# A change to a kernel

A Trainium2 kernel in raw Bass. Each change is traced through the code before it is run; then its result is given, and at the end why.

## The inputs

From the reference program:

~~~python
kernel_name = 'mk_recurrent_d4_jaxref_r8_5c59cd'
~~~

The reference program's inputs, by name, type and shape:

~~~text
L0_attn_resid_pre: float32 [4, 512, 128]
L0_attn_W_Q: float32 [16, 128, 64]
L0_attn_b_Q: float32 [16, 64]
L0_attn_W_K: float32 [16, 128, 64]
L0_attn_b_K: float32 [16, 64]
L0_attn_W_V: float32 [16, 128, 64]
L0_attn_b_V: float32 [16, 64]
L0_attn_W_O: float32 [16, 64, 128]
L0_attn_b_O: float32 [128]
L0_attn_ln1_w: float32 [128]
L0_attn_ln1_b: float32 [128]
L0_attn_ln2_w: float32 [128]
L0_attn_ln2_b: float32 [128]
L0_ffn_Wr: float32 [128, 16]
L0_ffn_br: float32 [16]
L0_ffn_W1: float32 [16, 128, 128]
L0_ffn_b1: float32 [16, 128]
L0_ffn_g1: float32 [16, 128]
L0_ffn_be1: float32 [16, 128]
L0_ffn_W2: float32 [16, 128, 128]
L0_ffn_b2: float32 [16, 128]
L1_attn_Wq: float32 [128, 32]
L1_attn_Wk: float32 [128, 32]
L1_attn_Wvdown: float32 [128, 32]
L1_attn_Wvup: float32 [32, 128]
L1_ffn_router_w: float32 [128, 8]
L1_ffn_router_b: float32 [8]
L1_ffn_expert_w: float32 [8, 128, 128]
L1_ffn_expert_b: float32 [8, 128]
L2_attn_W_in: float32 [512, 128]
L2_attn_conv_w: float32 [256, 1, 3]
L2_attn_conv_b: float32 [256]
L2_attn_W_x: float32 [96, 256]
L2_attn_W_dt: float32 [256, 64]
L2_attn_b_dt: float32 [256]
L2_attn_A_log: float32 [256, 16]
L2_attn_D_param: float32 [256]
L2_attn_W_out: float32 [128, 256]
L2_attn_gamma: float32 [128]
L2_attn_beta: float32 [128]
L2_ffn_rw1: float32 [128, 128]
L2_ffn_rb1: float32 [128]
L2_ffn_rw2: float32 [128, 8]
L2_ffn_rb2: float32 [8]
L2_ffn_we1: float32 [8, 128, 512]
L2_ffn_be1: float32 [8, 512]
L2_ffn_we2: float32 [8, 512, 128]
L2_ffn_be2: float32 [8, 128]
L3_attn_M_init: float32 [128, 128]
L3_attn_eta_w: float32 [128]
L3_attn_eta_b: float32 [1]
L3_attn_alpha_w: float32 [128]
L3_attn_alpha_b: float32 [1]
L3_attn_gate_w: float32 [128]
L3_attn_gate_b: float32 [1]
L3_attn_vg_w1: float32 [128, 128]
L3_attn_vg_w2: float32 [128, 128]
L3_ffn_router_w: float32 [8, 128]
L3_ffn_w_fc: float32 [8, 512, 128]
L3_ffn_w_proj: float32 [8, 128, 512]
L3_ffn_shared_fc: float32 [512, 128]
L3_ffn_shared_proj: float32 [128, 512]
~~~

## The kernel

This version passes the check below. Parts that the changes do not touch are left out, as marked.

~~~python
from contextlib import ExitStack
import concourse.bass as bass
from concourse import mybir
F32 = mybir.dt.float32
F32R = mybir.dt.float32r
U32 = mybir.dt.uint32
I32 = mybir.dt.int32
ALU = mybir.AluOpType
ACT = mybir.ActivationFunctionType
AX = mybir.AxisListType
P = 128
D = 128
B, S = 4, 512
T = S // P
# ... lines 15 to 17 left out
def build(nc, I, out):
    ctx = ExitStack()
    with ctx:
        def sb(name, shape, dt=F32, c=ctx, side="left"):
            return c.enter_context(nc.sbuf_tensor(name, shape, dt, side=side, allow_name_mangling=True))
        def sbr(name, shape, dt=F32, c=None):
            return sb(name, shape, dt, c, "right")
# ... lines 25 to 28 left out
            def link(ins):
                n[0] += 1
                ins.then_inc(chain, 1)
                eng.wait_ge(chain, n[0])
            return link
        PS = ctx.enter_context(nc.psum_tensor("banks", [P, 8, 512], F32))
        ident = sb("ident", [P, P])
# ... lines 36 to 86 left out
        Dp = sb("Dp", [P, 2])
        WoutT = sb("WoutT", [P, 2, D])
        gamma = sb("gamma", [P, D])
        beta = sb("beta", [P, D])
# ... lines 91 to 94 left out
        be1f = sb("be1f", [P, 8, 4])
# ... lines 96 to 127 left out
            return ap.rearrange("(p a) -> p a", a=1)
        def bcast(ap, n):
# ... lines 130 to 136 stand in the diff
        SLU = sb("SLU", [P, 2 * B * T], U32)
        WK0 = sb("WK0", [P, 2, B * T])
        XN = sb("XN", [P, T, D])
        XNT = sb("XNT", [P, S])
        SA = sb("SA", [P, T, D])
        stats = sb("stats", [P, T, 6])
        mv = sb("mv", [P, T, 2])
        rstd = sb("rstd", [P, T])
# ... lines 145 to 336 left out
        flat = "p t d -> p (t d)"
        def norm_pool(plink, var, rs):
            plink(nc.gpsimd.tensor_scalar(rs, var, EPS, None, ALU.add))
            return nc.gpsimd.tensor_tensor(rs, rs, neg_half[:, 0:rs.shape[1]], ALU.pow)
# ... lines 341 to 347 left out
        def norm_apply(dst, src, done=None):
            for t in range(T):
                last = nc.vector.tensor_scalar(dst[:, t, :], src[:, t, :], mv[:, t, 0:1], rstd[:, t:t + 1],
                                               ALU.subtract, ALU.mult)
                if done is not None:
                    last.then_inc(done, 1)
            return last
# ... lines 355 to 359 left out
        def mm(o, l, r, start=True, stop=True):
            return nc.tensor.matmul(o, l, r, start=start, stop=stop)
        lsems = []
        scope = [ExitStack()]
        def lsem(name):
            h = scope[0].enter_context(nc.semaphore(name))
            lsems.append(h)
            return h
# ... lines 368 to 470 left out
        def layer0():
            dv, pl = lsem("a0_dve_steps"), lsem("a0_pool_steps")
            var, rs1, rs2, xn, x1 = (lsem(f"a0_{k}") for k in ("var", "rstd", "rstd_again", "xn", "xn_again"))
# ... lines 474 to 476 left out
            sc, nm, ex, rc, pn = (lsem(f"a0_{k}") for k in ("scores", "neg_max", "exps", "inv_sums", "probs"))
            trA, trB, ptA, ptB = lsem("a0_trA"), lsem("a0_trB"), lsem("a0_ptA"), lsem("a0_ptB")
            pv, zs, cc, tz = lsem("a0_pv"), lsem("a0_z_stored"), lsem("a0_tail_shares"), lsem("a0_zeroed")
            sa, var2, rs3, sn, s_done = (lsem(f"a0_{k}") for k in ("attn_out", "var_out", "rstd_out", "norm_out", "attn_done"))
            shifted, expd, oh, sl, el = (lsem(f"f0_{k}") for k in ("shifted", "expd", "one_hots", "slots", "experts"))
# ... lines 482 to 488 left out
            NP = 8
# ... lines 490 to 492 left out
            NT = B * T
            NS = (2 * B * S + E * (P - 1)) // P
            NF = (NS + 3) // 4
# ... lines 496 to 540 left out
            with ExitStack() as c:
# ... lines 542 to 544 left out
                rb = sbr("rb", [P, NT], c=c)
# ... lines 546 to 552 left out
                NM = sbr("NM", [P, NG, 2], c=c)
                L = sbr("L", [P, NG, 2], c=c)
                R = sbr("R", [P, NG, 2], c=c)
# ... lines 556 to 566 left out
                mv2 = sbr("mv2", [P, T, 2], c=c)
# ... lines 568 to 591 left out
                GB = sbr("GB0", [P, 2, 4 * NF], c=c)
# ... lines 593 to 614 left out
                with nc.Block() as block:
# ... lines 616 to 891 left out
                    def _(act):
# ... lines 893 to 926 left out
                        def ffn_step(g):
# ... lines 928 to 933 left out
                            if 0 <= u < NF:
# ... lines 935 to 937 left out
                                for i in range(4):
                                    a = 4 * u + i
                                    last = nc.scalar.activation(GT[:, u % 2, i, :], four(4 + u % 2)[:, i, :], ACT.Gelu,
                                                                bias=GB[:, 1, a:a + 1], scale=GB[:, 0, a:a + 1])
# ... lines 942 to 984 left out
                    def _(v):
# ... lines 986 to 1061 left out
                        def row_max(n):
                            t = n % T
                            more = int(t < T - 1)
# ... lines 1065 to 1249 left out
        def layer1(b):
            X = X4[:, b, :, :]
            dv, pl = lsem("a1_dve_steps"), lsem("a1_pool_steps")
            var, rs, xn, xt, xts = (lsem(f"a1_{k}") for k in ("var", "rstd", "xn", "xT", "xT_stored"))
            qk, qks, vp, vs, sc = (lsem(f"a1_{k}") for k in ("qk", "qk_stored", "v", "v_stored", "scores"))
            sm, fi, fd, nm, ex, inv = (lsem(f"a1_{k}") for k in ("masked", "fills", "filled", "neg_max", "exps", "inv_sums"))
            tr, pt, pv, so = (lsem(f"a1_{k}") for k in ("transposes", "pT", "pv", "s_stored"))
            r = {k: lsem(f"f1_{k}") for k in ("logits", "shifted", "expd", "weights", "wT", "wT_stored", "bias")}
            yp, ad, gt = (lsem(f"f1_{k}") for k in ("outs", "added", "gate"))
            yg = s_back[min(b + 1, B - 1)]
            ya, gn, wt, wts, wo = (lsem(f"f1_next_{k}") for k in ("added", "gate", "choices_turned", "choices_stored", "biases"))
            NE = 8
            SCALE = 32.0 ** -0.5
            with ExitStack() as c:
# ... lines 1264 to 1269 left out
                NM = sbr("NM1", [P, T], c=c)
                MX = sbr("MX1", [P, T], c=c)
                L = sbr("L1", [P, T], c=c)
                R = sbr("R1", [P, T], c=c)
                ACC = sbr("ACC1", [P, T, D], c=c)
                GS = sbr("GS1", [P, T, D], c=c)
                YG = XN4[:, 0:2, :, :]
                YC = XN4[:, 2, :, :]
                with nc.Block() as block:
                    @block.gpsimd
                    def _(g):
                        plink = linker(g, pl)
# ... lines 1282 to 1348 left out
                    def _(act):
# ... lines 1350 to 1358 left out
                        def store_s(t):
                            act.wait_ge(pv, t + 1)
                            act.wait_ge(inv, t + 1)
                            nc.scalar.activation(SA[:, t, :], PS[:, 4 + t, 0:P], ACT.Copy,
                                                 scale=R[:, t:t + 1]).then_inc(so, 1)
# ... lines 1364 to 1381 left out
                        act.wait_ge(ad, NE)
                        nc.scalar.activation(GS[:, :, :], ACC[:, :, :], ACT.Silu).then_inc(gt, 1)
                        if b + 1 < B:
                            act.wait_ge(ya, 1)
                            nc.scalar.activation(YC[:, :, :], YC[:, :, :], ACT.Silu).then_inc(gn, 1)
                    @block.vector
                    def _(v):
                        link = linker(v, dv)
                        norm_stats(link, X).then_inc(var, 1)
                        v.wait_ge(rs, 1)
# ... lines 1392 to 1407 left out
                        shifted_logits(link, logit_rows(0, NE), br1, NE).then_inc(r["shifted"], 1)
# ... lines 1409 to 1411 left out
                        route_top(link, NE, 1, False).then_inc(r["weights"], 1)
                        row_max(2)
                        row_max(3)
                        v.wait_ge(r["bias"], 2)
                        for e in range(NE):
# ... lines 1417 to 1423 left out
                            if e < T:
                                v.wait_ge(ex, e + 1)
                                nc.vector.reciprocal(R[:, e:e + 1], L[:, e:e + 1]).then_inc(inv, 1)
                        if b + 1 < B:
                            v.wait_ge(wo, 1)
                            weigh_rows(v, link, b + 1, YG, YC, yg, 0).then_inc(ya, 1)
                        v.wait_ge(gt, 1)
                        v.wait_ge(so, T)
                        gate_and_add(link, GS[:, :, :], SA[:, :, :], X, X)
                        if b + 1 < B:
                            v.wait_ge(gn, 1)
                            gate_and_add(link, YC[:, :, :], SA4[:, b + 1, :, :], X4[:, b + 1, :, :], X4[:, b + 1, :, :])
# ... lines 1436 to 1450 stand in the diff
            NK = B * NS
            LAST = NK - 1
# ... lines 1453 to 1455 left out
            front_order = {4: (("xnt",),), 5: (("r1",),), 6: (("logits",),), 7: (("c", 0), ("c", 1)), 8: (("dbc",),),
# ... lines 1457 to 1459 left out
                    use(key[0], 0, *key[1:])
            spare_at = {}
# ... lines 1462 to 1471 stand in the diff
                    keys.append(("z", b, n - 12))
                for key in keys:
                    use(*key)
                spare_at[k] = keys
            use("wo", B - 1)
            def read(*key):
                return uses[key] + 1
            with ExitStack() as c:
                XM = sbr("XM", [P, 2, S], c=c)
# ... lines 1481 to 1504 stand in the diff
                with nc.Block() as block:
# ... lines 1506 to 1594 stand in the diff
                        def spare(key):
                            kind, b = key[0], key[1]
                            i = uses[key]
                            if i:
                                pe.wait_ge(m0, i)
                            o = PS[:, 0, :]
                            xt = XT[:, b % 2, 1:S + 1]
                            if kind == "xnt":
                                for t in range(T):
                                    pe.wait_ge(xn, b * T + t + 1)
# ... lines 1605 to 1607 left out
                            elif kind == "logits":
                                pe.wait_ge(m0, read("r1", b))
                                for t in range(T):
                                    last = mm(o[:, t * NE:(t + 1) * NE], H1[:, t * P:(t + 1) * P], rw2[:, 0:NE])
                            elif kind == "c":
# ... lines 1613 to 1619 stand in the diff
                                for m in range(2):
                                    last = mm(o[0:96, :], WxT[:, m, :], XM[:, m, :], start=m == 0, stop=m == 1)
                            elif kind == "dt":
                                last = mm(o, WdtT[0:96, key[2], :], DBC)
                            elif kind == "wT":
                                pe.wait_ge(wgs, b + 1)
                                for t in range(T):
                                    last = nc.tensor.transpose(o[0:NE, t * P:(t + 1) * P], WG2[:, b % 2, t, :], ident[:, :])
                            elif kind == "bias":
                                for t in range(T):
                                    last = mm(o[:, t * P:(t + 1) * P], WGT[0:NE, t * P:(t + 1) * P], be2f[0:NE, :])
# ... lines 1631 to 1637 stand in the diff
                                                  start=m == 0, stop=m == 1)
                            last.then_inc(mp, 1)
# ... lines 1640 to 1650 stand in the diff
                            pe.wait_ge(hs, g + 1)
                            if i == 0 and j >= 2:
                                pe.wait_ge(ad, j - 1)
                            for t in range(T):
# ... lines 1655 to 1671 stand in the diff
                        spare(("logits", 0))
                        spare(("c", 0, 0))
# ... lines 1674 to 1676 left out
                        spare(("dbc", 0))
                        hidden(2)
# ... lines 1679 to 1690 stand in the diff
                                if 2 * k + 4 + i < 4 * NE * B:
# ... lines 1692 to 1714 stand in the diff
                            act.wait_ge(mp, read("dbc", b))
                            nc.scalar.activation(DBC, PS[0:96, 0, :], ACT.Copy).then_inc(m0, 1)
                        def dt_parts(b, m):
                            act.wait_ge(mp, read("dt", b, m))
# ... lines 1719 to 1721 left out
                            nc.scalar.activation(E[:, m, :], o, ACT.Abs, bias=bdt[:, m:m + 1]).then_inc(m0, 1)
                        def dt_exp(b):
                            act.wait_ge(m0, read("dt", b, 1))
                            nc.scalar.activation(E, E, ACT.Exp, scale=-1.0).then_inc(dte, 1)
                            act.wait_ge(shifted, b + 1)
                            nc.scalar.activation(PR[:, :, 0:NE], PR[:, :, 0:NE], ACT.Exp).then_inc(expd, 1)
                        def dt_log(b):
                            act.wait_ge(cor, b + 1)
                            nc.scalar.activation(E, E, ACT.Ln, bias=1.0).then_inc(dtl, 1)
                        def z_silu(b, m):
                            act.wait_ge(mp, read("z", b, m))
                            nc.scalar.activation(ZS[:, m, :], o, ACT.Silu).then_inc(m0, 1)
                        def store_wT(b):
                            act.wait_ge(mp, read("wT", b))
                            nc.scalar.activation(WGT[0:NE, :], PS[0:NE, 0, :], ACT.Copy).then_inc(m0, 1)
# ... lines 1737 to 1761 stand in the diff
                        hidden(0)
                        x_silu(0, 1)
                        hidden(1)
                        dbc(0)
# ... lines 1766 to 1774 left out
                        for k in range(NK):
                            b, n = divmod(k, NS)
                            more = b + 1 < B
# ... lines 1778 to 1782 left out
                            if n == 9 and more:
# ... lines 1784 to 1786 left out
                            if n % 2 and k + 1 < NK:
                                for i in range(4):
# ... lines 1789 to 1794 stand in the diff
                                router(b + 1)
                            if n == 7 and more:
                                x_silu(b + 1, 1)
                            if n == 8 and more:
                                dbc(b + 1)
                            if n == 9 and more:
                                dt_parts(b + 1, 1)
                            if n == 10 and more:
                                dt_exp(b + 1)
                                dt_log(b + 1)
                            if n == 13:
                                z_silu(b, 1)
# ... lines 1807 to 1821 stand in the diff
                            nc.vector.tensor_tensor(lg, o[:, 0:T * NE].rearrange("p (t e) -> p t e", e=NE),
                                                    rb2[:, :].unsqueeze(1).to_broadcast([P, T, NE]), ALU.add).then_inc(m0, 1)
                            v.wait_ge(m0, read("logits", b))
                            link(nc.vector.reduce_max(rt[:, :, 0], lg, AX.X))
                            nc.vector.tensor_tensor(pr, lg, rep(rt[:, :, 0], NE), ALU.subtract).then_inc(shifted, 1)
                            best(link, lg, NE, 2)
                        def share(b):
                            pr = PR[:, :, 0:NE]
                            v.wait_ge(expd, b + 1)
                            link(nc.vector.tensor_tensor(pr, pr, OH[:, :, 0:NE], ALU.mult))
# ... lines 1832 to 1837 stand in the diff
                            v.wait_ge(m0, read("dt", b, 1))
# ... lines 1839 to 1860 stand in the diff
                            nc.vector.tensor_tensor(ACC[:, :, :].rearrange(flat), o, XN4[:, b, :, :].rearrange(flat),
                                                    ALU.add).then_inc(m0, 1)
                        def add_expert(j):
                            b, e = divmod(j, NE)
# ... lines 1865 to 1867 left out
                            else:
                                v.wait_ge(m0, read("bias", b))
                            for t in range(T):
                                last = nc.vector.scalar_tensor_tensor(ACC[:, t, :], PS[:, 6 + j % 2, t * P:(t + 1) * P],
                                                                      WG2[:, b % 2, t, e:e + 1], ACC[:, t, :], ALU.mult, ALU.add)
# ... lines 1873 to 1884 stand in the diff
                            for t in range(T):
                                last = nc.vector.bn_stats(st2[:, t, :], x[:, t, :])
                            link(last)
                            for t in range(T):
# ... lines 1889 to 1938 stand in the diff
                        finish(B - 1)
        w3 = ExitStack()
        s3 = ExitStack()
        w2 = ExitStack()
        def room_layer2():
            return sbr("we1", [P, 8, 512], c=w2), sbr("we2", [P, 8, 4, D], c=w2)
# ... lines 1945 to 1947 left out
        def load_layer2(sp):
            sp.dma_start(we1[:, :, :], I["L2_ffn_we1"].rearrange("e d h -> d e h")).then_inc(s_w2, 16)
# ... lines 1950 to 1990 left out
        def layer3(fcT, pjT):
            dv, pl = lsem("a3_dve_steps"), lsem("a3_pool_steps")
            var, rs, xn, xt, xts, lgs = (lsem(f"a3_{k}") for k in ("var", "rstd", "xn", "xT", "xT_stored", "logits"))
            nq2, ns, kr, km, eas, sg, sm, co, gp, gs_, gate = (lsem(f"a3_{k}") for k in (
# ... lines 1995 to 1997 left out
            ready, op, ot, h1, hs, ha, er, es, na, up = (lsem(f"a3_{k}") for k in (
                "ready", "outs", "outs_stored", "hidden", "silus", "silu_sums", "errors", "errors_stored", "decayed", "updates"))
            nq, nn, nrm, srt = (lsem(f"a3_{k}") for k in ("squares", "norm_sum", "norm_stored", "norm_root"))
            fo, fos, done = (lsem(f"a3_{k}") for k in ("final", "final_stored", "output"))
            shifted, expd = lsem("f3_shifted"), lsem("f3_expd")
            hp, rl, sqs, yp, ac = (lsem(f"f3_{k}") for k in ("shared_hidden", "shared_relus", "shared_squares", "shared_outs", "shared_stored"))
            oh, rk, pm, sl, rm, ix, xst = (lsem(f"f3_{k}") for k in (
# ... lines 2005 to 2014 left out
            NT = B * T
            NM = B * NC
            NS = (2 * B * S + E * (P - 1)) // P
            with ExitStack() as c:
# ... lines 2019 to 2067 left out
                GS = sbr("GS3", [P, 2, T, D], c=c)
                ACC = SA4
                RL = sbr("RL", [P, 2, S], c=c)
                HH = sbr("HH3", [P, 2, 4, S], c=c)
                XS = sbr("XS", [P, 4, D], c=c)
                XT = sbr("XT", [P, 2, P], c=c)
# ... lines 2074 to 2097 left out
                with nc.Block() as block:
# ... lines 2099 to 2115 left out
                    def _(g):
                        plink = linker(g, pl)
# ... lines 2118 to 2596 left out
        we1, we2 = room_layer2()
# ... lines 2598 to 2627 left out
~~~

## The check

Each version is built for the chip and then run in the instruction-level simulator with its race detector on. The run must end, and the outputs must be finite and agree with the reference within bounds. A version can fail by a data race, a semaphore race, a deadlock, NaN or inf, wrong values, a read of memory that it has not written, or a refusal by the build. The simulator fills memory that was never written with NaN and refuses most reads of bytes that still belong to an earlier tile. The race detector takes semaphore waits and drains, with what follows from them, as order. Queue order serves between TensorE's matmuls and transposes, except in the row-tile case below; on another engine it does not order a compute instruction's write after an earlier compute instruction's read, whatever the distance. It also counts as data races, when nothing orders them, two engines on one PSUM bank and 32-partition quadrant, reads included; two matmuls from different row tiles of one tiling mode into one bank and quadrant; and two Pool instructions in which different Q7 cores both read or both write the same 16 partitions, the cores being counted from each operand's start partition. A wait on an engine's compute instruction covers its earlier compute instructions. Most reads of SBUF or PSUM bytes last written under another tensor's name are refused, padding included.

## Change 1, to the kernel above

~~~diff
--- before.py
+++ after.py
@@ -130,7 +130,6 @@
             return ap.rearrange("(a n) -> a n", a=1).to_broadcast([P, n])
         xsort = nc.dram_tensor("xsort", (48 * P, D), F32).ap()
         ysort = nc.dram_tensor("ysort", (48 * P, D), F32).ap()
-        rowsd = nc.dram_tensor("rowsd", (B, 32, S), F32).ap()
         X4 = sb("X4", [P, B, T, D])
         XN4 = sb("XN4", [P, B, T, D])
         SA4 = sb("SA4", [P, B, T, D])
@@ -1436,15 +1435,13 @@
         def layer2():
             dv, pl = lsem("a2_dve_steps"), lsem("a2_pool_steps")
             var, rs, xn = (lsem(f"a2_{k}") for k in ("var", "rstd", "xn"))
-            wr, wj, dd = lsem("a2_conv_row_loaded"), lsem("a2_weights_scaled"), lsem("a2_diagonal")
+            wr, wj, zd, sl = lsem("a2_conv_row_loaded"), lsem("a2_weights_scaled"), lsem("a2_edges_zeroed"), lsem("a2_selectors")
             mp, m0 = lsem("a2_spare_bank_written"), lsem("a2_spare_bank_read")
             dte, cor, dtl, dts, dtx = (lsem(f"a2_{k}") for k in ("dt_exp", "dt_correction", "dt_log", "dt", "dt_x"))
-            rowd = lsem("a2_rows_written")
-            rb = [lsem(f"a2_b_row{i}") for i in range(3)]
-            rc = [lsem(f"a2_c_row{i}") for i in range(3)]
-            bm, ex, scn, hc, ya, yc = (lsem(f"a2_{k}") for k in ("inputs", "decays", "scans", "outs", "y_pool", "y_pe"))
-            yz, gs, gp, var2, rs2, xo = (lsem(f"a2_{k}") for k in (
-                "gated", "gate", "gate_scaled", "var_out", "rstd_out", "output"))
+            bcr, bp, cp = lsem("a2_bc_split"), lsem("a2_b_rows"), lsem("a2_c_rows")
+            bm, ex, scn, hc, ya = (lsem(f"a2_{k}") for k in ("inputs", "decays", "scans", "outs", "y"))
+            yz, gs, var2, rs2, xo2, xo = (lsem(f"a2_{k}") for k in (
+                "gated", "gate", "var_out", "rstd_out", "normed_out", "output"))
             shifted, expd, wgs = (lsem(f"f2_{k}") for k in ("shifted", "expd", "weights"))
             hp, hs, op_, ad = (lsem(f"f2_{k}") for k in ("hidden", "silus", "chunks", "added"))
             NS, NE = 16, 8
@@ -1462,10 +1459,10 @@
             for k in range(NK):
                 b, n = divmod(k, NS)
                 keys = []
-                if n == 1 and b:
+                if n == 1:
+                    keys.append(("bias", b))
+                if n == 3 and b:
                     keys.append(("wo", b - 1))
-                if n == 2:
-                    keys.append(("bias", b))
                 if b + 1 < B:
                     keys += [(key[0], b + 1, *key[1:]) for key in front_order.get(n, ())]
                 if n in (12, 13):
@@ -1481,24 +1478,23 @@
                 DT = sbr("DT", [P, 2, 2, S], c=c)
                 DTX = sbr("DTX", [P, 2, 2, S], c=c)
                 DA = sbr("DA", [P, 4, 2, S], c=c)
-                H = sbr("H", [P, 3, 2, S], c=c)
-                BR = sbr("BR", [P, 3, S], c=c)
-                CR = sbr("CR", [P, 3, S], c=c)
+                H = sbr("H", [P, 4, 2, S], c=c)
+                YY = sbr("YY", [P, 2, S], c=c)
+                BCR = sbr("BCR", [96, 2, S], F32R, c=c)
+                SEL = sbr("SEL", [96, 2 * NS], F32R, c=c)
                 HH = sbr("HH", [P, 4, S], c=c)
                 XT = sbr("XT2", [P, 2, S + 2], c=c)
                 ACC = sbr("ACC2", [P, T, D], c=c)
                 WJ = sbr("WJ", [P, 2, 3, P], c=c)
-                DD = sbr("DD", [P, P], c=c)
                 WG2 = sbr("WG2", [P, 2, T, NE], c=c)
                 st2 = sbr("st2b", [P, T, 6], c=c)
                 mv2 = sbr("mv2b", [P, T, 2], c=c)
                 rstd2 = sbr("rstd2b", [P, T], c=c)
+                shift = sbr("shiftb", [P, T], c=c)
+                shift2 = sbr("shift2b", [P, T], c=c)
                 E = EW[:, :, :].rearrange("p (m a) d -> p m (a d)", m=2)
                 ZS = SA4[:, 0:2, :, :].rearrange("p m t d -> p m (t d)")
                 GS = SA4[:, 2, :, :]
-                GB = SA4[:, 3, :, :]
-                GG = XN[:, :, :]
-                Y0 = SA[:, :, :].rearrange(flat)
                 H1 = XNT[:, :]
                 DBC = XNT[0:96, :]
                 wrow = DA[:, 0, :, :].rearrange("p m s -> p (m s)")[:, 0:768]
@@ -1506,89 +1502,48 @@
                     @block.sync
                     def _(sp):
                         sp.dma_start(wrow, bcast(I["L2_attn_conv_w"].rearrange("e a k -> (e a k)"), 768)).then_inc(wr, 16)
-                        def store_rows(b):
-                            sp.wait_ge(m0, read("dbc", b))
-                            sp.dma_start(rowsd[b], DBC[64:96, :]).then_inc(rowd, 16)
-                        def load_rows(k):
-                            b, n = divmod(k, NS)
-                            if n == 0:
-                                sp.wait_ge(rowd, 16 * (b + 1))
-                            if k >= 3:
-                                sp.wait_ge(bm, 2 * (k - 2))
-                            sp.dma_start(BR[:, k % 3, :], rowsd[b, n:n + 1, :].to_broadcast([P, S])).then_inc(rb[k % 3], 16)
-                            if k >= 3:
-                                sp.wait_ge(hc, 2 * (k - 2))
-                            sp.dma_start(CR[:, k % 3, :], rowsd[b, NS + n:NS + n + 1, :].to_broadcast([P, S])).then_inc(rc[k % 3], 16)
-                        store_rows(0)
-                        for k in range(NK):
-                            b, n = divmod(k, NS)
-                            if n == 12 and b + 1 < B:
-                                store_rows(b + 1)
-                            load_rows(k)
                     @block.gpsimd
                     def _(g):
                         plink = linker(g, pl)
                         def scales(b):
                             g.wait_ge(var, b + 1)
-                            norm_pool(plink, mv[:, :, 1], rstd[:, :]).then_inc(rs, 1)
-                        def correction(b):
-                            g.wait_ge(dte, b + 1)
-                            if b >= 2:
-                                g.wait_ge(bm, 2 * NS * (b - 1))
-                            t = DTX[:, b % 2, :, :]
-                            plink(nc.gpsimd.tensor_scalar(t, E, 1.0, -1.0, ALU.add, ALU.add))
-                            nc.gpsimd.tensor_tensor(t, E, t, ALU.subtract).then_inc(cor, 1)
-                        def inputs(k):
-                            b, n = divmod(k, NS)
-                            g.wait_ge(rb[k % 3], 16 * (k // 3 + 1))
-                            if n == 0:
-                                g.wait_ge(dtx, b + 1)
-                            if k >= 3:
-                                g.wait_ge(ya, k - 3 + (k - 3) // NS + 2)
-                                g.wait_ge(yc, k - 2)
-                            for m in range(2):
-                                nc.gpsimd.tensor_tensor(H[:, k % 3, m, :], DTX[:, b % 2, m, :], BR[:, k % 3, :],
-                                                        ALU.mult).then_inc(bm, 1)
+                            if b:
+                                g.wait_ge(xn, T * b)
+                            plink(norm_pool(plink, mv[:, :, 1], rstd[:, :]))
+                            plink(nc.gpsimd.tensor_tensor(shift[:, :], mv[:, :, 0], rstd[:, :], ALU.mult))
+                            nc.gpsimd.tensor_scalar(shift[:, :], shift[:, :], -1.0, None, ALU.mult).then_inc(rs, 1)
+                        def out_scales(b):
+                            g.wait_ge(var2, b + 1)
+                            if b:
+                                g.wait_ge(xo2, T * b)
+                            plink(norm_pool(plink, mv2[:, :, 1], rstd2[:, :]))
+                            plink(nc.gpsimd.tensor_tensor(shift2[:, :], mv2[:, :, 0], rstd2[:, :], ALU.mult))
+                            nc.gpsimd.tensor_scalar(shift2[:, :], shift2[:, :], -1.0, None, ALU.mult).then_inc(rs2, 1)
                         def add_y(k):
                             b, n = divmod(k, NS)
-                            if n == 0:
-                                g.wait_ge(m0, read("c", b, 0))
-                                if b:
-                                    g.wait_ge(yz, 2 * b)
-                                nc.gpsimd.tensor_tensor(Y0, XM[:, 0, :], Dp[:, 0:1].to_broadcast([P, S]), ALU.mult).then_inc(ya, 1)
-                            g.wait_ge(hc, 2 * k + 1)
-                            g.wait_ge(ya, k + b + 1)
-                            nc.gpsimd.tensor_tensor(Y0, Y0, H[:, k % 3, 0, :], ALU.add).then_inc(ya, 1)
-                        def gates(b):
-                            g.wait_ge(gs, b + 1)
-                            if b:
-                                g.wait_ge(xo, b)
-                            nc.gpsimd.tensor_tensor(GG, GS, gamma[:, :].unsqueeze(1).to_broadcast([P, T, D]), ALU.mult)
-                            plink(nc.gpsimd.tensor_tensor(GB, GS, beta[:, :].unsqueeze(1).to_broadcast([P, T, D]), ALU.mult))
-                            nc.gpsimd.tensor_tensor(GB, GB, X4[:, b, :, :], ALU.add).then_inc(gp, 1)
-                        def out_scales(b):
-                            g.wait_ge(var2, b + 1)
-                            norm_pool(plink, mv2[:, :, 1], rstd2[:, :]).then_inc(rs2, 1)
+                            if n == 0 and b:
+                                g.wait_ge(yz, b)
+                            for m in range(2):
+                                if n == 0:
+                                    plink(nc.gpsimd.tensor_scalar(YY[:, m, :], XM[:, m, :], Dp[:, m:m + 1], None, ALU.mult))
+                                else:
+                                    g.wait_ge(ya, 2 * k + m - 1)
+                                g.wait_ge(hc, 2 * k + m + 1)
+                                nc.gpsimd.tensor_tensor(YY[:, m, :], YY[:, m, :], H[:, k % 4, m, :], ALU.add).then_inc(ya, 1)
                         nc.gpsimd.memset(XT[:, :, 0:1], 0.0)
-                        nc.gpsimd.memset(XT[:, :, S + 1:S + 2], 0.0).then_inc(dd, 1)
-                        nc.gpsimd.tensor_scalar(DD[:, :], ident[:, :], Dp[:, 1:2], None, ALU.mult).then_inc(dd, 1)
+                        nc.gpsimd.memset(XT[:, :, S + 1:S + 2], 0.0).then_inc(zd, 1)
+                        nc.gpsimd.memset(BCR[0:32, :, :].bitcast(F32), 0.0).then_inc(zd, 1)
                         scales(0)
-                        correction(0)
-                        inputs(0)
-                        for k in range(NK):
+                        g.wait_ge(wj, 2)
+                        nc.gpsimd.memset(DA[:, :, 1, 0:1], 0.0).then_inc(zd, 1)
+                        for k in range(1, NK):
                             b, n = divmod(k, NS)
-                            if k + 1 < NK:
-                                inputs(k + 1)
-                            add_y(k)
-                            if n == 1 and b:
-                                gates(b - 1)
+                            add_y(k - 1)
                             if n == 2 and b + 1 < B:
                                 scales(b + 1)
-                            if n == 3 and b:
+                            if n == 4 and b:
                                 out_scales(b - 1)
-                            if n == 10 and b + 1 < B:
-                                correction(b + 1)
-                        gates(B - 1)
+                        add_y(LAST)
                         out_scales(B - 1)
                     @block.tensor
                     def _(pe):
@@ -1613,7 +1568,7 @@
                                 m = key[2]
                                 if b == 0 and m == 0:
                                     pe.wait_ge(wj, 2)
-                                    pe.wait_ge(dd, 1)
+                                    pe.wait_ge(zd, 1)
                                 for j in range(3):
                                     last = mm(o, WJ[:, m, j, :], XT[:, b % 2, j:j + S], start=j == 0, stop=j == 2)
                             elif kind == "dbc":
@@ -1631,7 +1586,7 @@
                             elif kind == "z":
                                 last = mm(o, WinT[:, 2 + key[2], :], xt)
                             elif kind == "wo":
-                                pe.wait_ge(yz, 2 * b + 2)
+                                pe.wait_ge(yz, b + 1)
                                 for t in range(T):
                                     for m in range(2):
                                         last = mm(o[:, t * P:(t + 1) * P], ZS[:, m, t * P:(t + 1) * P], WoutT[:, m, :],
@@ -1640,11 +1595,11 @@
                         def hidden(g):
                             j, i = divmod(g, 4)
                             b, e = divmod(j, NE)
-                            if g >= 4:
-                                pe.wait_ge(hs, g - 3)
+                            if g >= 3:
+                                pe.wait_ge(hs, g - 2)
                             if e == 0 and i == 0:
                                 pe.wait_ge(m0, read("xnt", b))
-                            mm(PS[:, 2 + i, :], we1[:, e, i * P:(i + 1) * P], XT[:, b % 2, 1:S + 1]).then_inc(hp, 1)
+                            mm(PS[:, 3 + g % 3, :], we1[:, e, i * P:(i + 1) * P], XT[:, b % 2, 1:S + 1]).then_inc(hp, 1)
                         def chunk(g):
                             j, i = divmod(g, 4)
                             e = j % NE
@@ -1655,17 +1610,21 @@
                                 last = mm(PS[:, 6 + j % 2, t * P:(t + 1) * P], HH[:, i, t * P:(t + 1) * P],
                                           we2[:, e, i, :], start=i == 0 and t == 0, stop=i == 3 and t == T - 1)
                             last.then_inc(op_, 1)
-                        def sum_y(k):
+                        def b_row(k):
                             b, n = divmod(k, NS)
                             if n == 0:
-                                pe.wait_ge(m0, read("c", b, 1))
-                                if b:
-                                    pe.wait_ge(yz, 2 * b)
-                                else:
-                                    pe.wait_ge(dd, 2)
-                                mm(PS[:, 1, :], DD[:, :], XM[:, 1, :], start=True, stop=False)
-                            pe.wait_ge(hc, 2 * k + 2)
-                            mm(PS[:, 1, :], ident[:, :], H[:, k % 3, 1, :], start=False, stop=n == NS - 1).then_inc(yc, 1)
+                                pe.wait_ge(bcr, b + 1)
+                            if k:
+                                pe.wait_ge(bm, k)
+                            else:
+                                pe.wait_ge(sl, 1)
+                                pe.wait_ge(zd, 2)
+                            mm(PS[:, 1, :], SEL[:, n:n + 1].to_broadcast([96, P]), BCR[:, b % 2, :]).then_inc(bp, 1)
+                        def c_row(k):
+                            b, n = divmod(k, NS)
+                            if k:
+                                pe.wait_ge(hc, 2 * k)
+                            mm(PS[:, 2, :], SEL[:, NS + n:NS + n + 1].to_broadcast([96, P]), BCR[:, b % 2, :]).then_inc(cp, 1)
                         pe.wait_ge(s_w2, 32)
                         spare(("xnt", 0))
                         spare(("r1", 0))
@@ -1679,12 +1638,16 @@
                         spare(("dt", 0, 0))
                         hidden(3)
                         spare(("dt", 0, 1))
+                        b_row(0)
+                        b_row(1)
+                        c_row(0)
                         spare(("wT", 0))
+                        b_row(2)
                         for k in range(NK):
                             for i in range(2):
                                 chunk(2 * k + i)
                             if k:
-                                sum_y(k - 1)
+                                c_row(k)
                             for key in spare_at[k][:1]:
                                 spare(key)
                             for i in range(2):
@@ -1692,23 +1655,34 @@
                                     hidden(2 * k + 4 + i)
                             for key in spare_at[k][1:]:
                                 spare(key)
-                        sum_y(LAST)
+                            if k + 3 < NK:
+                                b_row(k + 3)
                         spare(("wo", B - 1))
                     @block.scalar
                     def _(act):
                         o = PS[:, 0, :]
+                        def apply_in(b):
+                            act.wait_ge(rs, b + 1)
+                            for t in range(T):
+                                nc.scalar.activation(XN4[:, b, t, :], X4[:, b, t, :], ACT.Identity, bias=shift[:, t:t + 1],
+                                                     scale=rstd[:, t:t + 1]).then_inc(xn, 1)
+                        def apply_out(b):
+                            act.wait_ge(rs2, b + 1)
+                            for t in range(T):
+                                nc.scalar.activation(XN4[:, b, t, :], XN4[:, b, t, :], ACT.Identity, bias=shift2[:, t:t + 1],
+                                                     scale=rstd2[:, t:t + 1]).then_inc(xo2, 1)
                         def turn_in(b):
                             act.wait_ge(mp, uses["xnt", b] + 1)
                             nc.scalar.activation(XT[:, b % 2, 1:S + 1], o, ACT.Copy).then_inc(m0, 1)
                         def router(b):
                             act.wait_ge(mp, read("r1", b))
                             if b:
-                                act.wait_ge(rowd, 16 * b)
+                                act.wait_ge(bcr, b)
                             nc.scalar.activation(H1, o, ACT.Silu, bias=rb1[:, :]).then_inc(m0, 1)
                         def x_silu(b, m):
                             act.wait_ge(mp, read("c", b, m))
                             if b:
-                                act.wait_ge(ya, (NS + 1) * (b - 1) + 1)
+                                act.wait_ge(ya, 2 * NS * (b - 1) + 2)
                                 act.wait_ge(dtx, b)
                             nc.scalar.activation(XM[:, m, :], o, ACT.Silu, bias=convb[:, m:m + 1]).then_inc(m0, 1)
                         def dbc(b):
@@ -1737,25 +1711,27 @@
                         def gate(b):
                             act.wait_ge(ad, NE * (b + 1))
                             if b:
-                                act.wait_ge(gp, b)
+                                act.wait_ge(xo, b)
                             nc.scalar.activation(GS, ACC[:, :, :], ACT.Silu).then_inc(gs, 1)
                         def hidden(g):
                             j, i = divmod(g, 4)
                             act.wait_ge(hp, g + 1)
                             if j:
                                 act.wait_ge(op_, g - 3)
-                            nc.scalar.activation(HH[:, i, :], PS[:, 2 + i, :], ACT.Silu, bias=be1f[:, j % NE, i:i + 1]).then_inc(hs, 1)
+                            nc.scalar.activation(HH[:, i, :], PS[:, 3 + g % 3, :], ACT.Silu, bias=be1f[:, j % NE, i:i + 1]).then_inc(hs, 1)
                         def decays(k):
                             b, n = divmod(k, NS)
                             if n == 0:
                                 act.wait_ge(dts, b + 1)
                             if k == 0:
                                 act.wait_ge(wj, 2)
+                                act.wait_ge(zd, 3)
                             if k >= 4:
-                                act.wait_ge(scn, 2 * (k - 3))
+                                act.wait_ge(scn, k - 3)
                             for m in range(2):
-                                nc.scalar.activation(DA[:, k % 4, m, :], DT[:, b % 2, m, :], ACT.Exp,
+                                nc.scalar.activation(DA[:, k % 4, m, m:], DT[:, b % 2, m, m:], ACT.Exp,
                                                      scale=Aneg[:, m, n:n + 1]).then_inc(ex, 1)
+                        apply_in(0)
                         turn_in(0)
                         router(0)
                         x_silu(0, 0)
@@ -1789,6 +1765,10 @@
                                     hidden(2 * k + 2 + i)
                             if n == 1 and b:
                                 gate(b - 1)
+                            if n == 3 and more:
+                                apply_in(b + 1)
+                            if n == 4 and b:
+                                apply_out(b - 1)
                             if n == 4 and more:
                                 turn_in(b + 1)
                             if n == 5 and more:
@@ -1807,15 +1787,15 @@
                             if n == 14 and more:
                                 store_wT(b + 1)
                         gate(B - 1)
+                        apply_out(B - 1)
                     @block.vector
                     def _(v):
                         link = linker(v, dv)
                         o = PS[:, 0, :]
                         def stats_in(b):
+                            if b:
+                                v.wait_ge(rs, b)
                             norm_stats(link, X4[:, b, :, :]).then_inc(var, 1)
-                        def apply_in(b):
-                            v.wait_ge(rs, b + 1)
-                            norm_apply(XN4[:, b, :, :], X4[:, b, :, :], xn)
                         def choose(b):
                             v.wait_ge(mp, read("logits", b))
                             lg, pr = LG[:, :, 0:NE], PR[:, :, 0:NE]
@@ -1832,6 +1812,16 @@
                             link(nc.vector.reduce_sum(rt[:, :, 3], pr, AX.X))
                             link(nc.vector.reciprocal(rt[:, :, 3], rt[:, :, 3]))
                             nc.vector.tensor_tensor(WG2[:, b % 2, :, :], pr, rep(rt[:, :, 3], NE), ALU.mult).then_inc(wgs, 1)
+                        def split(b):
+                            v.wait_ge(m0, read("dbc", b))
+                            link(nc.vector.tensor_copy(BCR[64:96, b % 2, :], DBC[64:96, :]))
+                            nc.vector.tensor_tensor(BCR[32:64, b % 2, :], DBC[64:96, :], BCR[64:96, b % 2, :].bitcast(F32),
+                                                    ALU.subtract).then_inc(bcr, 1)
+                        def correction(b):
+                            v.wait_ge(dte, b + 1)
+                            t = DTX[:, b % 2, :, :]
+                            link(nc.vector.tensor_scalar(t, E, 1.0, -1.0, ALU.add, ALU.add))
+                            nc.vector.tensor_tensor(t, E, t, ALU.subtract).then_inc(cor, 1)
                         def dt_sums(b):
                             d = DT[:, b % 2, :, :]
                             v.wait_ge(cor, b + 1)
@@ -1839,22 +1829,30 @@
                             link(nc.vector.tensor_tensor(d, d, DTX[:, b % 2, :, :], ALU.add))
                             v.wait_ge(dtl, b + 1)
                             nc.vector.tensor_tensor(d, d, E, ALU.add).then_inc(dts, 1)
+                        def dt_x(b):
                             v.wait_ge(dts, b + 1)
                             v.wait_ge(m0, read("c", b, 1))
-                            nc.vector.tensor_tensor(DTX[:, b % 2, :, :], d, XM[:, :, :], ALU.mult).then_inc(dtx, 1)
-                        def scans(k):
+                            nc.vector.tensor_tensor(DTX[:, b % 2, :, :], DT[:, b % 2, :, :], XM[:, :, :], ALU.mult).then_inc(dtx, 1)
+                        def inputs(k):
                             b, n = divmod(k, NS)
+                            v.wait_ge(bp, k + 1)
+                            v.wait_ge(dtx, b + 1)
+                            if k >= 4:
+                                v.wait_ge(ya, 2 * (k - 3))
+                            nc.vector.tensor_tensor(H[:, k % 4, :, :], DTX[:, b % 2, :, :],
+                                                    PS[:, 1, :].unsqueeze(1).to_broadcast([P, 2, S]), ALU.mult).then_inc(bm, 1)
+                        def scan(k):
+                            h = H[:, k % 4, :, :].rearrange("p m s -> p (m s)")
+                            v.wait_ge(bm, k + 1)
+                            v.wait_ge(ex, 2 * k + 2)
+                            nc.vector.tensor_tensor_scan(h, DA[:, k % 4, :, :].rearrange("p m s -> p (m s)"), h, 0.0,
+                                                         ALU.mult, ALU.add).then_inc(scn, 1)
+                        def outs(k):
+                            v.wait_ge(cp, k + 1)
+                            v.wait_ge(scn, k + 1)
                             for m in range(2):
-                                v.wait_ge(bm, 2 * k + m + 1)
-                                v.wait_ge(ex, 2 * k + m + 1)
-                                h = H[:, k % 3, m, :]
-                                nc.vector.tensor_tensor_scan(h, DA[:, k % 4, m, :], h, 0.0, ALU.mult, ALU.add).then_inc(scn, 1)
-                        def outs(k):
-                            v.wait_ge(rc[k % 3], 16 * (k // 3 + 1))
-                            for m in range(2):
-                                v.wait_ge(scn, 2 * k + m + 1)
-                                h = H[:, k % 3, m, :]
-                                nc.vector.tensor_tensor(h, h, CR[:, k % 3, :], ALU.mult).then_inc(hc, 1)
+                                h = H[:, k % 4, m, :]
+                                nc.vector.tensor_tensor(h, h, PS[:, 2, :], ALU.mult).then_inc(hc, 1)
                         def biases(b):
                             v.wait_ge(mp, read("bias", b))
                             v.wait_ge(gs, b)
@@ -1873,12 +1871,12 @@
                             last.then_inc(ad, 1)
                         def gated(b):
                             v.wait_ge(m0, read("z", b, 1))
-                            v.wait_ge(ya, (NS + 1) * (b + 1))
-                            nc.vector.tensor_tensor(ZS[:, 0, :], ZS[:, 0, :], Y0, ALU.mult).then_inc(yz, 1)
-                            v.wait_ge(yc, NS * (b + 1))
-                            nc.vector.tensor_tensor(ZS[:, 1, :], ZS[:, 1, :], PS[:, 1, :], ALU.mult).then_inc(yz, 1)
+                            v.wait_ge(ya, 2 * NS * (b + 1))
+                            nc.vector.tensor_tensor(ZS, ZS, YY[:, :, :], ALU.mult).then_inc(yz, 1)
                         def out_stats(b):
                             v.wait_ge(mp, read("wo", b))
+                            if b:
+                                v.wait_ge(rs2, b)
                             x = XN4[:, b, :, :]
                             nc.vector.tensor_tensor(x.rearrange(flat), o, x.rearrange(flat), ALU.add).then_inc(m0, 1)
                             v.wait_ge(m0, read("wo", b))
@@ -1889,50 +1887,60 @@
                                 last = nc.vector.bn_aggr(mv2[:, t, :], st2[:, t, :])
                             last.then_inc(var2, 1)
                         def finish(b):
-                            v.wait_ge(rs2, b + 1)
-                            v.wait_ge(gp, b + 1)
-                            for t in range(T):
-                                last = nc.vector.scalar_tensor_tensor(XN4[:, b, t, :], XN4[:, b, t, :], mv2[:, t, 0:1], GG[:, t, :],
-                                                                      ALU.subtract, ALU.mult)
-                            link(last)
-                            for t in range(T):
-                                last = nc.vector.scalar_tensor_tensor(X4[:, b, t, :], XN4[:, b, t, :], rstd2[:, t:t + 1], GB[:, t, :],
-                                                                      ALU.mult, ALU.add)
-                            last.then_inc(xo, 1)
+                            x = XN4[:, b, :, :]
+                            v.wait_ge(xo2, T * (b + 1))
+                            link(nc.vector.tensor_tensor(x, x, gamma[:, :].unsqueeze(1).to_broadcast([P, T, D]), ALU.mult))
+                            link(nc.vector.tensor_tensor(x, x, beta[:, :].unsqueeze(1).to_broadcast([P, T, D]), ALU.add))
+                            v.wait_ge(gs, b + 1)
+                            link(nc.vector.tensor_tensor(x, x, GS, ALU.mult))
+                            nc.vector.tensor_tensor(X4[:, b, :, :], X4[:, b, :, :], x, ALU.add).then_inc(xo, 1)
                         stats_in(0)
+                        nc.vector.tensor_tensor(SEL[:, :], ident[0:96, 64:96], ident[0:96, 32:64], ALU.add).then_inc(sl, 1)
                         v.wait_ge(wr, 16)
                         for m in range(2):
                             row = wrow[:, 384 * m:384 * (m + 1)].rearrange("p (e k) -> p k e", k=3)
                             nc.vector.tensor_tensor(WJ[:, m, :, :], WinT[:, m, :].unsqueeze(1).to_broadcast([P, 3, P]), row,
                                                     ALU.mult).then_inc(wj, 1)
-                        apply_in(0)
                         choose(0)
+                        split(0)
+                        correction(0)
                         share(0)
                         dt_sums(0)
+                        dt_x(0)
+                        inputs(0)
+                        inputs(1)
                         for k in range(NK):
                             b, n = divmod(k, NS)
                             more = b + 1 < B
-                            scans(k)
-                            outs(k)
-                            if n == 2 and b:
+                            scan(k)
+                            if n == 1 and b:
+                                gated(b - 1)
+                            if k:
+                                outs(k - 1)
+                            if k + 2 < NK:
+                                inputs(k + 2)
+                            if n == 3 and b:
                                 out_stats(b - 1)
                             if n == 2:
                                 biases(b)
                             if n % 2 == 0 and k:
                                 add_expert(k // 2 - 1)
-                            if n == 0 and b:
-                                gated(b - 1)
                             if n == 2 and more:
                                 stats_in(b + 1)
-                            if n == 3 and more:
-                                apply_in(b + 1)
-                            if n == 4 and b:
+                            if n == 5 and b:
                                 finish(b - 1)
-                            if n == 7 and more:
+                            if n == 6 and more:
                                 choose(b + 1)
+                            if n == 9 and more:
+                                split(b + 1)
+                            if n == 10 and more:
+                                correction(b + 1)
                             if n == 11 and more:
                                 share(b + 1)
                                 dt_sums(b + 1)
+                            if n == 13 and more:
+                                dt_x(b + 1)
+                        outs(LAST)
                         add_expert(NE * B - 1)
                         gated(B - 1)
                         out_stats(B - 1)
~~~

### Trace

1. The diff in order.
 - DRAM `rowsd` goes.
 - Semaphores: `dd`, `rowd`, `rb`, `rc`, `yc`, `gp` go; `zd`, `sl`, `bcr`, `bp`, `cp`, `xo2` come.
 - Spare keys: "bias" moves to n=1, "wo" to n=3.
 - SBUF: `H` grows to 4 slots; `YY`, `BCR`, `SEL`, `shift`, `shift2` are new; `BR`, `CR`, `DD`, `GB`, `GG`, `Y0` go.
 - sync: the row DMAs go.
 - Pool: scales with shifts, a new `add_y` on `YY`/`XM`, edge memsets.
 - PE: hidden ring on banks 3-5, `b_row` on bank 1, `c_row` on bank 2.
 - ACT: `apply_in`, `apply_out`, `DA[..., m:]`.
 - DVE: `split`, `correction`, `dt_x`, `inputs`, one joined `scan`, `outs`, `finish`.

2. Selector values. `SEL` = `ident[0:96, 64:96] + ident[0:96, 32:64]`, so column j holds 1 in rows 64+j and 32+j, and 0 in rows 0-31. `BCR[64:96]` is the rounded copy and `BCR[32:64]` the remainder. Column n picks B row n and column 16+n picks C row n. Both SBUF inputs of the subtraction start at partition 64, one quadrant. Rows 0-31 are memset before `zd` reaches 2, which `b_row(0)` awaits. The rows are right.

3. Is the joined scan correct at the seam? Flat element 512 uses `DA[:, k%4, 1, 0]`. Pool zeroes it after `wj` 2, since `wrow` lies over slot 0, and ACT waits `zd` 3 before its first decay. ACT writes `m:`, so the zero survives all trips. Decays at k=4 wait `scn` 1, which is scan 0. The seam holds.

4. Ring of `H`. `inputs(4)` waits `ya` 2, both halves of `add_y(0)`. `inputs(63)` waits `ya` 120, which is `add_y(59)`, slot 3 in both. The DVE at trip k issues `inputs(k+2)`, needing `add_y(k-2)`, which needs `outs(k-2)` from trip k-1. No cycle there.

5. Banks 1 and 2. `b_row(k)` waits `bm >= k`, so `inputs(k-1)` has read bank 1. `c_row(k)` waits `hc >= 2k`, so both halves of `outs(k-1)` have read bank 2. The readers wait `bp` and `cp` at k+1. At trip 20 PE issues `b_row(23)` after `bm` 23, from `inputs(22)`, also trip 20. The banks are ordered.

6. Hidden ring. PE `hidden(g)` waits `hs >= g-2` before bank 3+g%3. At k=1, `hidden(7)` needs `hs` 5, so ACT `hidden(4)`, which waits `op_` 1 from `chunk(0)`. At k=3, `hidden(11)` needs ACT `hidden(8)`, which waits `op_` 5 from `chunk(4)` at k=2. ACT emits four at each odd trip, so the printed waits progress. The omitted ACT lines before that loop are not guessed at.

7. Normalisation. `scales(b)` waits `xn >= T*b` before rewriting `rstd` and `shift`, and `stats_in(b)` waits `rs >= b` before rewriting `mv`. `out_scales` uses `xo2`, and `out_stats` uses `rs2`. The bias `-mean*rstd` matches Identity's scale and bias. PE's xnt waits `xn`, and `biases` inherits that through `mp`. These close.

8. `DTX` is now written by DVE `correction`. Are the older DVE reads ordered before it? The readers increment `bm`, and each `scan(k)` waits `bm >= k+1`. At batch 1, n=10, `correction(2)` follows scan 26's wait for `bm` 27, past the last batch 0 reader at 16. Closed.

9. `XM`: who writes it before Pool reads it? ACT writes it in `x_silu(b, m)`. The removed `add_y` had `g.wait_ge(m0, read("c", b, 0))`. The new one has only `if n == 0 and b: g.wait_ge(yz, b)`, then
 `plink(nc.gpsimd.tensor_scalar(YY[:, m, :], XM[:, m, :], Dp[:, m:m + 1], None, ALU.mult))`.
 The `hc` wait stands after this instruction.

10. Later batches. At b=1, n=0 Pool waits `yz` 1, from `gated(0)`, which DVE issues at k=17. DVE ran `dt_x(1)` at k=13 after waiting `m0` for `("c", 1, 1)`. ACT's writes therefore precede Pool's reads, and the same chain serves b=2 and b=3.

11. Batch 0. Pool's list before `add_y(0)`: edge memsets, BCR memset, `scales(0)` with `var` 1, `g.wait_ge(wj, 2)`, DA memset, then k=1 calls `add_y(0)`. With k=0, b=0 no wait applies. Could `var` or `wj` imply `XM`? Both come from DVE: `stats_in(0)` reads `X4`, and the `WJ` products need `wr`, `WinT` and `wrow`. Neither waits on any `x_silu`. Nothing orders the read after the write.

12. Which comes first in time? ACT `x_silu(0, 0)` waits for PE's `("c", 0, 0)`. PE waits `wj` 2 for it, and also `m0` for "logits", incremented by `choose(0)`, which DVE issues after both `WJ` products. Pool needs only `wj` 2 and then a tiny memset. The `XM[:, 0, :]` read thus starts well before any write. `XM` is allocated in this layer's own stack, so the bytes are unwritten or last written under an earlier tensor's name on the right side.

13. How does it show? At the moment of the read there is no `XM` write to pair it with; the unordered pair completes only when ACT writes later. The refusal of an unwritten or foreign-name read fires at the Pool instruction itself. The same gap is also a Pool-read against ACT-write race, the second candidate. NaN through `YY` would come later still.

14. Forecast: the missing `XM` wait in batch 0 is certain on every plausible timing and is met at the start of layer 2. The other new accesses close on printed waits. A read of bytes not yet written under `XM`'s name is expected first, with a data race as the nearest alternative.

Verdict before the run: it reads memory that it has not written, or goes out of bounds (chance of passing: 4 in 100).

### Result

The version read memory that it had not written, or went out of bounds.

~~~text
RuntimeError: Attempt to read data for sbuf tensor XM_9955 (id: 206) accessed memory that's potentially conflicting with
  - fc_stage_8199 (line 22, 
~~~

## Trying a fix

Trace steps 9 to 13 found this fault: the refused read of `XM_9955` is Pool's `add_y(0)` running before any `x_silu` write, over bytes that `fc_stage_8199` wrote. The message is cut after "line 22". One wait for `read("c", b, 1)` covers both halves of `XM`.

~~~diff
--- before.py
+++ after.py
@@ -1522,4 +1522,6 @@
                         def add_y(k):
                             b, n = divmod(k, NS)
+                            if n == 0:
+                                g.wait_ge(m0, read("c", b, 1))
                             if n == 0 and b:
                                 g.wait_ge(yz, b)
~~~

ACT increments `m0` for `("c", b, 1)` after both `x_silu` writes, so Pool then reads completed halves of `XM`. The spare bank's turns put later `m0` increments after the counted ones. The batch 0 producers need nothing from `add_y(0)`, and the `zd` memsets come earlier, so no cycle appears. No space or increment is added. A second fault, in the shorter hidden ring or in left-out ACT waits, could still have been hidden. Chance of passing: 80 in 100.

The patched version passed the check.

The pass confirms that the one added wait was enough and that it hid no second fault in the simulator; the patched version was not run on a chip. It cures the fault. For batch 0 the `m=0` product gives up its overlap with `x_silu(0, 1)`. A wait for `read("c", b, m)` inside the loop would keep that overlap. In later batches the order already held through `yz`, as step 10 found.

## Why change 1 failed

The rule on bytes last written under another tensor's name comes from the check. Before the change, `add_y` had `g.wait_ge(m0, read("c", b, 0))` ahead of its `XM` read. A chip would be harmed too: the Trainium skill's architecture page says engines run in parallel and synchronise only through semaphores, so `YY` could start from stale data and batch 0 would then be wrong (not run).

The trace in hindsight. The forecast was right. Steps 9, 11 and 12 decided it, and they hold. Step 13's choice of a refused read over a race is settled by the message. Step 6 set aside left-out ACT lines, and step 12's likely timing rested on printed dependencies. The patched version keeps the joined scan, the bank 1 and 2 handoffs, the hidden ring and the `DTX` reuse unchanged, and its pass settles those doubts for the simulator only.

To carry over. When a rewrite replaces a function's waits, list each removed wait with the buffer it protected, and check that the first batch, where an `if b` guard skips the remaining wait, still orders its read after the other engine's first write.
